# A change to a kernel

A Trainium2 kernel in Tile for eight cores. Each change is traced through the code before it is run; then its result is given, and at the end why.

## The inputs

From the reference program:

~~~python
kernel_name = 'mk_macaron_d1_jaxref_r8_72aaf0'
_drawn_inputs = setup_float32
def setup_float32(seed: int=0):
    np.random.seed(seed)
    _w = jnp.asarray
    def _L0_attn_setup():
        import jax, jax.numpy as jnp
        import numpy as np
        N_HEADS = 16
        ROPE_BASE = 10000.0
        def _rope(x):
            B, L, H, Dh = x.shape
            half = Dh // 2
            inv_freq = 1.0 / ROPE_BASE ** (jnp.arange(0, half, dtype=jnp.float32) / half)
            ang = jnp.arange(L, dtype=jnp.float32)[:, None] * inv_freq[None, :]
            cos = jnp.concatenate([jnp.cos(ang), jnp.cos(ang)], axis=-1).astype(x.dtype)
            sin = jnp.concatenate([jnp.sin(ang), jnp.sin(ang)], axis=-1).astype(x.dtype)
            cos = cos[None, :, None, :]
            sin = sin[None, :, None, :]
            x1, x2 = (x[..., :half], x[..., half:])
            rot = jnp.concatenate([-x2, x1], axis=-1)
            return x * cos + rot * sin
        key = jax.random.key(0)
        k1, k2, k3 = jax.random.split(key, 3)
        B, L, D = (2, 256, 128)
        x = jax.random.normal(k1, (B, L, D), dtype=jnp.float32)
        w_qkv = jax.random.normal(k2, (3 * D, D), dtype=jnp.float32) * D ** (-0.5)
        w_out = jax.random.normal(k3, (D, D), dtype=jnp.float32) * D ** (-0.5)
        return {'x': x, 'w_qkv': w_qkv, 'w_out': w_out}
    _L0_attn_in = _L0_attn_setup()
    def _L0_ffn_setup():
        import jax, jax.numpy as jnp
        import numpy as np
        B, S, D, E, F = (2, 256, 128, 14, 256)
        key = jax.random.key(0)
        k = jax.random.split(key, 4)
        h = jax.random.normal(k[0], (B, S, D), dtype=jnp.float32)
        router_w = jax.random.normal(k[1], (D, E), dtype=jnp.float32) * 0.02
        w1 = jax.random.uniform(k[2], (E, D, F), dtype=jnp.float32, minval=-1.0, maxval=1.0) * float(np.sqrt(6.0 / D))
        w2 = jax.random.uniform(k[3], (E, F, D), dtype=jnp.float32, minval=-1.0, maxval=1.0) * float(np.sqrt(6.0 / F))
        b1 = jnp.zeros((E, F), dtype=jnp.float32)
        b2 = jnp.zeros((E, D), dtype=jnp.float32)
        return {'h': h, 'router_w': router_w, 'w1': w1, 'b1': b1, 'w2': w2, 'b2': b2}
    _L0_ffn_in = _L0_ffn_setup()
    _d = {'L0_attn_x': _L0_attn_in['x'], 'L0_attn_w_qkv': _L0_attn_in['w_qkv'], 'L0_attn_w_out': _L0_attn_in['w_out'], 'L0_ffn_router_w': _L0_ffn_in['router_w'], 'L0_ffn_w1': _L0_ffn_in['w1'], 'L0_ffn_b1': _L0_ffn_in['b1'], 'L0_ffn_w2': _L0_ffn_in['w2'], 'L0_ffn_b2': _L0_ffn_in['b2']}
    _x0 = _d['L0_attn_x']
    _d['L0_attn_x'] = jax.random.normal(jax.random.fold_in(jax.random.key(0), 1), (4, 1024, 128), dtype=_x0.dtype)
    del _x0
    return _d
def setup_float32(seed=0):
    import zlib
    import numpy as np
    out = dict(_drawn_inputs(seed))
    spreads = {'L0_ffn_b1': (0.0, 0.711), 'L0_ffn_b2': (0.0, 0.684)}
    factors = {}
    for name, (base, spread) in spreads.items():
        noise = np.random.default_rng([zlib.crc32(name.encode()), seed]).standard_normal(out[name].shape)
        drawn = base * np.exp(spread * noise) if base else spread * noise
        out[name] = jnp.asarray(drawn.astype(out[name].dtype))
    for name, factor in factors.items():
        out[name] = (out[name] * factor).astype(out[name].dtype)
    return out
def setup_inputs():
    return {k: jnp.asarray(v).astype(jnp.bfloat16) for k, v in setup_float32(0).items()}
~~~

## The kernel

This version passes the check below.

~~~python
from functools import partial
import numpy as np
import ml_dtypes
import concourse.tile as tile
from concourse import mybir
import concourse.bass as bass
from concourse.libnrt import (
    PhysicalAddress,
    get_dma_mask_from_physical,
    logical_to_physical_core_id,
)
BF = mybir.dt.bfloat16
F32 = mybir.dt.float32
U32 = mybir.dt.uint32
AF = mybir.ActivationFunctionType
OP = mybir.AluOpType
ENG = mybir.EngineType
NE = 14
SCALE = 8.0 ** -0.5
def input_shard_spec():
    return {"L0_attn_x": (("core_a", "core_b"), "hbm", None)}
def _tables():
    p = np.arange(128)
    d = p % 8
    inv = 1.0 / 10000.0 ** (np.arange(4, dtype=np.float32) / 4.0)
    ang = np.arange(1024, dtype=np.float32)[:, None] * inv[None, :].astype(np.float32)
    perm = (4 * np.arange(128)[None, :] + np.arange(4)[:, None]).reshape(-1)
    perm = np.concatenate([perm, 512 + perm])
    c, s = np.cos(ang)[perm], np.sin(ang)[perm]
    cos = c[:, d % 4].T
    sin = s[:, d % 4].T
    tab = np.zeros((2, 128, 1024), np.float32)
    for h in range(2):
        tab[h, :, :512] = cos[:, h * 512 : h * 512 + 512]
        tab[h, :, 512:] = sin[:, h * 512 : h * 512 + 512]
    cf = np.zeros((128, 176), np.float32)
    cf[:, :14] = np.arange(14)[None, :]
    cf[:, 160:] = p[:, None] // 8 == np.arange(16)[None, :]
    cf[:, 18:22] = -0.5
    cf[:, 22] = np.e
    cf[:, 32:160] = np.eye(128)
    cb = np.eye(128).astype(np.float32)
    sel = np.zeros((NE, NE, 128), np.float32)
    for e in range(NE):
        sel[e, e, :] = 1.0
    bf = ml_dtypes.bfloat16
    blob = np.concatenate([cf.view(bf), cb.astype(bf)], axis=1)
    return tab.astype(bf), blob, sel.astype(bf)
def kernel(tc, ins, outs):
    nc = tc.nc
    x_in, out = ins["L0_attn_x"], outs[0]
    tab_np, cb_np, sel_np = _tables()
    tab_d = nc.inline_tensor(tab_np, name="rope_tab")
    cb_d = nc.inline_tensor(cb_np, name="const_bf16")
    sel_d = nc.inline_tensor(sel_np, name="const_sel")
    pid = nc.sync.partition_id()
    with (
        tc.sbuf_pool(name="const", bufs=1) as cp,
        tc.sbuf_pool(name="work", bufs=2) as wp,
        tc.sbuf_pool(name="probs", bufs=6) as prp,
        tc.psum_pool(name="ps", bufs=1) as pp,
    ):
        x0 = cp.tile([128, 4, 128], BF, name="x0")
        nc.sync.dma_start(out=x0[:], in_=x_in[0].rearrange("(p t) d -> p t d", t=4))
        cblob = cp.tile([128, 480], BF, name="cblob")
        nc.scalar.dma_start(out=cblob[:], in_=cb_d[:, :])
        w1 = cp.tile([128, NE, 256], BF, name="w1")
        nc.sync.dma_start(out=w1[:], in_=ins["L0_ffn_w1"][:, :, :].rearrange("e d f -> d e f"))
        rw = cp.tile([128, NE], BF, name="rw")
        nc.scalar.dma_start(out=rw[:], in_=ins["L0_ffn_router_w"][:, :])
        sel = cp.tile([NE, NE, 128], BF, name="sel")
        nc.scalar.dma_start(out=sel[:], in_=sel_d[:, :, :])
        bias = cp.tile([NE, 384], BF, name="bias")
        wq = cp.tile([128, 4, 128], BF, name="wq")
        nc.scalar.dma_start(
            out=wq[:, :3], in_=ins["L0_attn_w_qkv"][:, :].rearrange("(c p) d -> p c d", p=128)
        )
        nc.scalar.dma_start(out=wq[:, 3], in_=ins["L0_attn_w_out"][:, :])
        w2 = cp.tile([128, NE, 2, 128], BF, name="w2")
        nc.sync.dma_start(
            out=w2[:], in_=ins["L0_ffn_w2"][:, :, :].rearrange("e (p c) d -> p e c d", c=2)
        )
        tab = cp.tile([128, 1024], BF, name="tab")
        nc.sync.dma_start(
            out=tab[:], in_=tab_d[bass.ds(pid % 2, 1), :, :].rearrange("o p f -> p (o f)")
        )
        cf = cblob[:, :352].bitcast(F32)
        ident = cblob[:, 352:]
        identf = cf[:, 32:160]
        iota = cf[:, :NE]
        neghalf = cf[:, 18:22]
        w1v = w1[:].rearrange("d e (f c) -> d e c f", c=2)
        b1v = bias[:, :256].rearrange("e (f c) -> e c f", c=2)
        b2v = bias[:, 256:]
        warm = cp.tile([128, 512], BF, name="warm")
        nc.vector.memset(warm[:], 0.0)
        def keep_warm(k, tag="acc"):
            pz = pp.tile([128, 512], F32, tag=tag, name="pz")
            for _ in range(k):
                nc.tensor.matmul(pz[:], warm[:, :128], warm[:], start=True, stop=True)
        vaug = cp.tile([128, 8, 4, 4, 32], BF, name="vaug")
        vflat = vaug[:].rearrange("p k i (w jj) c -> p k (i w) jj c", jj=2)
        nc.gpsimd.memset(vaug[:, :4], 0.0)
        nc.vector.memset(vaug[:, 4:], 0.0)
        nc.gpsimd.dma_start(out=bias[:, :256], in_=ins["L0_ffn_b1"][:, :])
        nc.gpsimd.dma_start(out=bias[:, 256:], in_=ins["L0_ffn_b2"][:, :])
        wT = cp.tile([128, 6, 128], BF, name="wT")
        def prep_weights():
            pw = pp.tile([128, 4, 128], BF, tag="o", name="pw")
            for c in range(4):
                nc.tensor.transpose(pw[:, c], wq[:, c], ident)
            nc.scalar.copy(wT[:, :4], pw[:])
            for c in range(2):
                src = wT[:, c].rearrange("p (h t u) -> p h t u", t=2, u=4)
                dst = wT[:, 4 + c].rearrange("p (h t u) -> p h t u", t=2, u=4)
                nc.gpsimd.tensor_scalar(dst[:, :, 0], src[:, :, 1], -1.0, 1.0, op0=OP.mult, op1=OP.mult)
                nc.gpsimd.tensor_copy(dst[:, :, 1], src[:, :, 0])
        relaxed = [False]
        busy = set()
        def layernorm(xs, T):
            st = wp.tile([128, T, 6], F32, tag=f"st{T}", name="st")
            mv = wp.tile([128, T, 2], F32, tag=f"mv{T}", name="mv")
            for t in range(T):
                nc.vector.bn_stats(st[:, t], xs[:, t])
            for t in range(T):
                nc.vector.bn_aggr(mv[:, t], st[:, t])
            ve = wp.tile([128, T], F32, tag=f"ve{T}", name="ve")
            nc.vector.tensor_scalar(ve[:], mv[:, :, 1], 1e-5, None, op0=OP.add)
            rs = wp.tile([128, T], F32, tag=f"rs{T}", name="rs")
            nc.gpsimd.tensor_tensor(rs[:], ve[:], neghalf[:, :T], op=OP.pow)
            yield
            if relaxed[0]:
                yield
            h = wp.tile([128, T, 128], BF, tag=f"h{T}", name="h")
            for t in range(T):
                nc.vector.tensor_scalar(
                    h[:, t], xs[:, t], mv[:, t, 0:1], rs[:, t : t + 1], op0=OP.subtract, op1=OP.mult
                )
            return h
        def transposed(h, T, key):
            ps = pp.tile([128, T, 128], BF, tag="m", name="psT")
            for t in range(T):
                nc.tensor.transpose(ps[:, t], h[:, t], ident)
            hT = wp.tile([128, T * 128], BF, tag=f"hT{key}", name="hT", bufs=4)
            nc.vector.tensor_copy(hT[:], ps[:].rearrange("p t n -> p (t n)"))
            return hT
        def front(xs, T, use_act):
            n = T * 128
            h = yield from layernorm(xs, T)
            yield
            hT = transposed(h, T, f"f{T}")
            yield
            lg = pp.tile([128, T, 16], F32, tag="m", name="lg")
            for t in range(T):
                nc.tensor.matmul(lg[:, t, :NE], hT[:, t * 128 : t * 128 + 128], rw[:], start=True, stop=True)
            ls = wp.tile([128, T, NE], F32, tag=f"ls{T}", name="ls")
            nc.vector.tensor_copy(ls[:], lg[:, :, :NE])
            mx = wp.tile([128, T, 8], F32, tag=f"mx{T}", name="mx")
            ix = wp.tile([128, T, 8], U32, tag=f"ix{T}", name="ix")
            oh = wp.tile([128, T, NE], BF, tag=f"oh{T}", name="oh")
            for t in range(T):
                nc.vector.max(mx[:, t], ls[:, t])
            for t in range(T):
                nc.vector.max_index(ix[:, t], mx[:, t], ls[:, t])
            ixf = wp.tile([128, T], F32, tag=f"ixf{T}", name="ixf")
            nc.vector.tensor_copy(ixf[:], ix[:, :, 0])
            for t in range(T):
                nc.vector.tensor_scalar(oh[:, t], iota, ixf[:, t : t + 1], None, op0=OP.is_equal)
            yield
            if relaxed[0]:
                yield
            po = pp.tile([NE, n], BF, tag="m", name="po")
            for t in range(T):
                nc.tensor.transpose(po[:, t * 128 : t * 128 + 128], oh[:, t], ident)
            ohT = wp.tile([NE, n], BF, tag=f"ohT{T}", name="ohT", bufs=4)
            nc.vector.tensor_copy(ohT[:], po[:])
            yield
            sh = wp.tile([128, T, NE], F32, tag=f"sh{T}", name="sh")
            nc.gpsimd.tensor_tensor(
                sh[:], ls[:], mx[:, :, 0:1].to_broadcast([128, T, NE]), op=OP.subtract
            )
            ex = wp.tile([128, T, NE], F32, tag=f"ex{T}", name="ex", bufs=4)
            if use_act:
                nc.scalar.activation(ex[:], sh[:], AF.Exp)
            else:
                nc.gpsimd.tensor_tensor(
                    ex[:], cf[:, 22:23].unsqueeze(1).to_broadcast([128, T, NE]), sh[:], op=OP.pow
                )
            return hT[:], ohT[:], ex
        def gate(ex, T):
            sm = wp.tile([128, T], F32, tag=f"sm{T}", name="sm")
            nc.vector.reduce_sum(sm[:], ex[:], axis=mybir.AxisListType.X)
            gw = wp.tile([128, T], F32, tag=f"gw{T}", name="gw")
            nc.vector.reciprocal(gw[:], sm[:])
            nc.vector.tensor_scalar(gw[:], gw[:], 0.5, None, op0=OP.mult)
            return gw
        def masks_by_dma(M, ohT, T):
            n = T * 128
            dr = tc.dram_tile([NE, n], BF)
            nc.sync.dma_start(out=dr[:, :], in_=ohT)
            nc.sync.dma_start(out=M, in_=dr.unsqueeze(0).to_broadcast([128, NE, n]))
        def hidden(T, tag):
            busy.add(tag)
            return pp.tile([128, 2, T * 128], F32, tag=tag, name="hid")
        def masks(T):
            return wp.tile([128, NE, T * 128], BF, tag=f"M{T}", name="M")
        def moe_up(T, hT, ohT, M, hid, per, lead=2, by_pe=False):
            n = T * 128
            xm = wp.tile([128, NE, n], BF, tag=f"xm{T}", name="xm")
            chunks = [range(e0, min(e0 + per, NE)) for e0 in range(0, NE, per)]
            def prepare(es):
                ee = slice(es[0], es[-1] + 1)
                if by_pe:
                    pm = pp.tile([128, per, n], F32, tag="S", name="pm", bufs=2)
                    for e in es:
                        nc.tensor.matmul(pm[:, e - es[0]], sel[:, e], ohT, start=True, stop=True)
                    nc.scalar.copy(M[:, ee], pm[:, : len(es)])
                nc.vector.tensor_tensor(
                    xm[:, ee], M[:, ee], hT.unsqueeze(1).to_broadcast([128, len(es), n]), op=OP.mult
                )
            def up(es):
                for e in es:
                    for c in range(2):
                        nc.tensor.matmul(
                            hid[:, c], w1v[:, e, c], xm[:, e], start=(e == 0 and c == 0), stop=False,
                            skip_group_check=True,
                        )
            fill = by_pe and T == 2
            for k in range(min(lead, len(chunks))):
                prepare(chunks[k])
                if fill:
                    keep_warm(2 + 2 * k)
                    yield
            for k in range(len(chunks)):
                yield 1
                if k + lead < len(chunks):
                    prepare(chunks[k + lead])
                up(chunks[k])
            yield
            for c in range(2):
                nc.tensor.matmul(hid[:, c], b1v[:, c], ohT, start=False, stop=(c == 1), skip_group_check=True)
        def moe_gelu(hid, T):
            g = wp.tile([128, 2, T * 128], BF, tag=f"g{T}", name="g")
            nc.scalar.activation(g[:], hid[:], AF.Gelu)
            busy.discard("hid")
            return g
        def moe_down(xs, T, res, ohTs, exs, M, g, on_act):
            n = T * 128
            per = T // len(ohTs)
            def bias2():
                for u, ohT in enumerate(ohTs):
                    s = slice(u * per * 128, (u + 1) * per * 128)
                    a = (ohT, b2v) if T == 1 else (b2v, ohT)
                    nc.tensor.matmul(po2[:, s], *a, start=False, stop=True, skip_group_check=True)
            def gates():
                gs = [gate(ex, per) for ex in exs]
                return [gs[t // per][:, t % per : t % per + 1] for t in range(T)]
            gm = wp.tile([128, NE, 2, n], BF, tag=f"gm{T}", name="gm")
            po2 = pp.tile([128, n], F32, tag="o", name="po2")
            busy.add("o")
            step = 2 if T == 2 else 4
            chunks = [range(e0, min(e0 + step, NE)) for e0 in range(0, NE, step)]
            def masked(es):
                ee, ne = slice(es[0], es[-1] + 1), len(es)
                nc.vector.tensor_tensor(
                    gm[:, ee],
                    M[:, ee].unsqueeze(2).to_broadcast([128, ne, 2, n]),
                    g[:].unsqueeze(1).to_broadcast([128, ne, 2, n]),
                    op=OP.mult,
                )
            masked(chunks[0])
            for k, es in enumerate(chunks):
                yield 1
                if k + 1 < len(chunks):
                    masked(chunks[k + 1])
                for e in es:
                    for c in range(2):
                        first = e == 0 and c == 0
                        if T == 1:
                            nc.tensor.matmul(po2[:], gm[:, e, c], w2[:, e, c], start=first, stop=False, skip_group_check=True)
                        else:
                            nc.tensor.matmul(po2[:], w2[:, e, c], gm[:, e, c], start=first, stop=False, skip_group_check=True)
            gw = gates()
            bias2()
            if T == 1:
                nc.vector.scalar_tensor_tensor(
                    res[:, 0], po2[:], gw[0], xs[:, 0], op0=OP.mult, op1=OP.add
                )
                busy.discard("o")
                return
            yield
            oT = wp.tile([128, n], BF, tag=f"oT{T}", name="oT")
            if on_act:
                nc.scalar.copy(oT[:], po2[:])
            else:
                nc.vector.tensor_copy(oT[:], po2[:])
            busy.discard("o")
            yield
            pb = pp.tile([128, T, 128], BF, tag="m", name="pb")
            for t in range(T):
                nc.tensor.transpose(pb[:, t], oT[:, t * 128 : t * 128 + 128], ident)
            for t in range(T):
                nc.vector.scalar_tensor_tensor(
                    res[:, t], pb[:, t], gw[t], xs[:, t], op0=OP.mult, op1=OP.add
                )
        def run(g):
            while True:
                try:
                    next(g)
                except StopIteration as s:
                    return s.value
        x1 = cp.tile([128, 4, 128], F32, name="x1")
        qm = cp.tile([128, 16, 512], BF, name="qm")
        kvo = [cp.tile([128, 512], BF, name=f"kvo{g}") for g in range(2)]
        kvr = [cp.tile([128, 512], BF, name=f"kvr{g}") for g in range(2)]
        def qkv(g):
            ts = slice(2 * g, 2 * g + 2)
            h2 = yield from layernorm(x1[:, ts], 2)
            yield
            hT = transposed(h2, 2, "a")
            yield
            pq = pp.tile([128, 2, 256], F32, tag="S", name="pq", bufs=2)
            pr = pp.tile([128, 2, 256], F32, tag="S", name="pr", bufs=2)
            for rot, t in ((4, pr), (0, pq)):
                for c in range(2):
                    nc.tensor.matmul(t[:, c], wT[:, (1 - c) + rot], hT[:], start=True, stop=True)
            pv = pp.tile([128, 2, 128], F32, tag="m", name="pv")
            for t in range(2):
                nc.tensor.matmul(pv[:, t], hT[:, t * 128 : t * 128 + 128], wT[:, 2], start=True, stop=True)
            rot = pr
            if g == 0:
                rot = wp.tile([128, 2, 256], BF, tag="rot", name="rot", bufs=1)
                nc.scalar.copy(rot[:], pr[:])
            nc.scalar.copy(kvo[g][:, 256:], pv[:].rearrange("p t d -> p (t d)"))
            yield
            s = slice(g * 256, g * 256 + 256)
            cos, sin = tab[:, s], tab[:, 512 + g * 256 : 768 + g * 256]
            a = wp.tile([128, 2, 256], BF, tag="ra", name="ra")
            b = wp.tile([128, 2, 256], BF, tag="rb", name="rb")
            nc.vector.tensor_tensor(a[:], pq[:], cos.unsqueeze(1).to_broadcast([128, 2, 256]), op=OP.mult)
            nc.vector.tensor_tensor(b[:], rot[:], sin.unsqueeze(1).to_broadcast([128, 2, 256]), op=OP.mult)
            nc.vector.tensor_tensor(kvo[g][:, :256], a[:, 0], b[:, 0], op=OP.add)
            q = wp.tile([128, 256], BF, tag="q", name="q")
            nc.vector.tensor_tensor(q[:], a[:, 1], b[:, 1], op=OP.add)
            def separate(j):
                for h in range(j, 16, 4):
                    nc.vector.tensor_scalar(qm[:, h, s], q[:], cf[:, 160 + h : 161 + h], None, op0=OP.mult)
            separate(0)
            expand_v(kvo[g], 2 * g)
            exchange(g)
            expand_v(kvr[g], 2 * g + 1)
            for j in range(1, 4):
                yield
                separate(j)
        def expand_v(src, slot):
            v = src[:, 256:].rearrange("p (t iw jj d) -> p t iw jj d", t=2, iw=8, jj=2)
            for jj in range(2):
                nc.gpsimd.tensor_copy(
                    vflat[:, 2 * slot : 2 * slot + 2, :, jj, 16 * jj : 16 * jj + 8], v[:, :, :, jj]
                )
        def phys(logical):
            return PhysicalAddress.from_phys(logical_to_physical_core_id(logical))
        def hop(arm, rank):
            base = arm.logical - arm.logical % 8
            dst = phys(base + rank)
            return dst, get_dma_mask_from_physical(arm.pa.phys, dst.phys)
        def exchange(g):
            with tc.collective(
                replica_groups=[list(range(8))], shared_outs=[kvr[g][:]], sems=1, stream=f"x{g}"
            ) as cc:
                (rs,) = cc.sems
                for arm in tc.SwitchCoreId([ENG.Pool], n=128):
                    dst, mask = hop(arm, arm.logical % 8 ^ 1)
                    cc.remote_dma(
                        kvr[g][:], kvo[g][:], remote_sem=rs, pid=dst.pnc, routing_id=dst.rid,
                        dma_engine_mask=mask,
                    )
                    cc.wait_inc(rs, mask.bit_count(), acquire=[kvr[g][:]])
        def both(main, side):
            side = list(side)
            for _ in main:
                for g in list(side):
                    try:
                        next(g)
                    except StopIteration:
                        side.remove(g)
            return side
        def alternate(*gens):
            both(gens[0], gens[1:])
            for g in gens[1:]:
                run(g)
        class Result:
            def __init__(self, g):
                self.g, self.v = g, None
            def __iter__(self):
                self.v = yield from self.g
        def dummy(func):
            d = wp.tile([128, 1], F32, tag="dummy", name="dummy")
            nc.scalar.activation(d[:], cf[:, 22:23], func)
        order = tc.manual_schedule(engines={ENG.PE, ENG.Activation, ENG.DVE})
        order.__enter__()
        ts = [slice(0, 2), slice(2, 4)]
        dummy(AF.Gelu)
        keep_warm(9)
        fr = [Result(front(x0[:, ts[g]], 2, False)) for g in range(2)]
        f0, f1 = (iter(f) for f in fr)
        next(f0)
        next(f1)
        for jj in range(2):
            nc.vector.memset(vflat[:, :, :, jj, 16 * jj + 8 : 16 * jj + 9], 1.0)
        next(f0)
        next(f0)
        keep_warm(3)
        next(f1)
        next(f0)
        keep_warm(1)
        next(f1)
        keep_warm(2)
        next(f0)
        run(f0)
        hT0, ohT0, ex0 = fr[0].v
        M0, M1 = masks(2), masks(2)
        hid0 = hidden(2, "hid")
        i0 = moe_up(2, hT0, ohT0, M0[:], hid0, 4, by_pe=True)
        next(i0)
        next(f1)
        next(i0)
        next(i0)
        next(i0)
        next(f1)
        run(f1)
        hT1, ohT1, ex1 = fr[1].v
        masks_by_dma(M1[:], ohT1, 2)
        run(i0)
        g0 = moe_gelu(hid0, 2)
        prep_weights()
        d0 = moe_down(x0[:, ts[0]], 2, x1[:, ts[0]], [ohT0], [ex0], M0, g0, True)
        for _ in range(9):
            next(d0)
        hid1 = hidden(2, "acc")
        i1 = moe_up(2, hT1, ohT1, M1[:], hid1, 2)
        def second():
            g1 = moe_gelu(hid1, 2)
            dummy(AF.Exp)
            yield
            yield from moe_down(x0[:, ts[1]], 2, x1[:, ts[1]], [ohT1], [ex1], M1, g1, False)
            yield from qkv(1)
        sec = second()
        first = qkv(0)
        next(i1)
        next(i1)
        run(d0)
        next(first)
        next(i1)
        next(i1)
        next(first)
        next(first)
        next(i1)
        next(first)
        run(i1)
        next(sec)
        keep_warm(6, "o")
        next(first)
        x2 = cp.tile([128, 4, 128], F32, name="x2")
        xo = cp.tile([128, 4, 128], BF, name="xo")
        kts = []
        for g in range(2):
            for src in (kvo[g], kvr[g]):
                kts += [src[:, :128], src[:, 128:256]]
        side = []
        crowded = [False]
        def attention():
            pend = None
            accs = {}
            for t0, T, keys, key_acc, off, done in phases:
                QB = T * 128
                nk = 512 // QB
                qs = slice(t0 * 128, t0 * 128 + QB)
                for k0 in range(keys[0], keys[1], nk):
                    for j in range(4):
                        pts = []
                        for ih in range(2):
                            sp = pp.tile([128, 2, nk, QB], F32, tag="S", name="sp", bufs=2)
                            for kk in range(nk):
                                for i2 in range(2):
                                    i = ih * 2 + i2
                                    r = slice(32 * i, 32 * i + 32) if crowded[0] else slice(0, 128)
                                    nc.tensor.matmul(
                                        sp[:, i2, kk], kts[k0 + kk][r], qm[r, 4 * i + j, qs],
                                        start=True, stop=True,
                                    )
                            pt = prp.tile([128, 2, nk, QB], BF, tag="pt", name="pt")
                            nc.scalar.activation(pt[:], sp[:], AF.Exp, scale=SCALE)
                            pts.append(pt)
                            if ih == 0:
                                yield
                        if pend:
                            pend()
                        fresh = key_acc not in accs
                        if fresh:
                            accs[key_acc] = pp.tile([128, 2, QB], F32, tag="acc", name="acc")
                        a = accs[key_acc][:, :, off : off + QB]
                        end = done if k0 + nk == keys[1] and j == 3 else None
                        pend = partial(weigh, a, pts, k0, j, nk, fresh, t0, T, end)
                        yield
            pend()
        def weigh(acc, pts, k0, j, nk, fresh, t0, T, done):
            for kk in range(nk):
                for i in range(4):
                    r = slice(32 * i, 32 * i + 32)
                    nc.tensor.matmul(
                        acc[r, j // 2], vaug[:, k0 + kk, i, j], pts[i // 2][:, i % 2, kk],
                        start=fresh and kk == 0, stop=done is not None and kk == nk - 1,
                        skip_group_check=True,
                    )
            if done is not None:
                of = wp.tile([128, 2, T * 128], F32, tag=f"of{T}", name="of")
                nc.vector.tensor_copy(of[:], acc)
                side.append(chain(normalise(of, t0, T), done))
        def normalise(of, t0, T):
            yield
            pt_ = pp.tile([128, T, 2, 128], F32, tag="m", name="ptT")
            for t in range(T):
                for w in range(2):
                    nc.tensor.transpose(pt_[:, t, w], of[:, w, t * 128 : t * 128 + 128], identf)
            rc = wp.tile([128, T, 2, 8], F32, tag=f"rc{T}", name="rc")
            nc.vector.reciprocal(rc[:], pt_[:].rearrange("p t w (h c) -> p t w h c", c=16)[:, :, :, :, 8])
            ot = wp.tile([128, T, 128], BF, tag=f"ot{T}", name="ot")
            for t in range(T):
                pt5 = pt_[:, t].rearrange("p w (i jj c) -> p w i jj c", i=4, jj=2)
                o5 = ot[:, t].rearrange("p (i w jj d) -> p i w jj d", i=4, w=2, jj=2)
                rc5 = rc[:, t].rearrange("p w (i jj) -> p w i jj", jj=2)
                for w in range(2):
                    nc.vector.tensor_tensor(
                        o5[:, :, w], pt5[:, w, :, :, :8],
                        rc5[:, w].unsqueeze(3).to_broadcast([128, 4, 2, 8]), op=OP.mult,
                    )
            yield
            pa = pp.tile([128, T, 128], BF, tag="m", name="pa")
            for t in range(T):
                nc.tensor.transpose(pa[:, t], ot[:, t], ident)
            at = wp.tile([128, T, 128], BF, tag=f"at{T}", name="at")
            nc.vector.tensor_copy(at[:], pa[:])
            yield
            pj = pp.tile([128, T, 128], F32, tag="m", name="pj")
            for t in range(T):
                nc.tensor.matmul(pj[:, t], at[:, t], wT[:, 3], start=True, stop=True)
            nc.vector.tensor_tensor(x2[:, t0 : t0 + T], pj[:], x1[:, t0 : t0 + T], op=OP.add)
        class Early:
            M = hid = None
            left = 2
            ohTs, exs = [None, None], [None, None]
            def tile(self, t):
                hT, ohT, ex = yield from front(x2[:, t : t + 1], 1, True)
                self.ohTs[t], self.exs[t] = ohT, ex
                if self.M is None:
                    self.M, self.hid = masks(2), hidden(2, "hid")
                s = slice(t * 128, t * 128 + 128)
                masks_by_dma(self.M[:, :, s], ohT, 1)
                for _ in range(5):
                    yield
                yield from moe_up(1, hT, ohT, self.M[:, :, s], self.hid[:, :, s], 4)
                self.left -= 1
                if t == 0:
                    return
                yield
                while self.left:
                    yield
                g = moe_gelu(self.hid, 2)
                keep_warm(8, "o")
                yield
                yield from moe_down(x2[:, 0:2], 2, xo[:, 0:2], self.ohTs, self.exs, self.M, g, False)
                yield
                gather(0)
        early = Early()
        third = {}
        def third_up():
            hT, ohT, ex = yield from front(x2[:, 2:3], 1, True)
            M = masks(1)
            masks_by_dma(M[:], ohT, 1)
            for _ in range(5):
                yield
            hid = hidden(1, "hid")
            yield from moe_up(1, hT, ohT, M[:], hid, 4)
            third.update(hid=hid, M=M, ohT=ohT, ex=ex)
        def third_down():
            g = moe_gelu(third["hid"], 1)
            yield
            yield from moe_down(
                x2[:, 2:3], 1, xo[:, 2:3], [third["ohT"]], [third["ex"]], third["M"], g, False
            )
        def last():
            hT, ohT, ex = yield from front(x2[:, 3:4], 1, False)
            M, hid = masks(1), hidden(1, "acc")
            yield from moe_up(1, hT, ohT, M[:], hid, 8, by_pe=True)
            g = moe_gelu(hid, 1)
            yield
            yield from moe_down(x2[:, 3:4], 1, xo[:, 3:4], [ohT], [ex], M, g, False)
        def chain(*gens):
            for g in gens:
                yield from g
        allx = [cp.tile([128, 7, 256], BF, name=f"allx{p}") for p in range(2)]
        outv = out[:, :, :].rearrange("b (h p t) d -> p (b h) (t d)", h=2, t=4)
        def gather(p):
            xof = xo[:, 2 * p : 2 * p + 2].rearrange("p t d -> p (t d)")
            cols = slice(256 * p, 256 * p + 256)
            with tc.collective(
                replica_groups=[list(range(8))], shared_outs=[allx[p][:]], sems=1, stream=f"gather{p}"
            ) as cc:
                (rs,) = cc.sems
                for arm in tc.SwitchCoreId([ENG.Pool], n=128):
                    rank = arm.logical % 8
                    if rank != 0:
                        dst, mask = hop(arm, 0)
                        cc.remote_dma(
                            allx[p][:, rank - 1], xof, remote_sem=rs, pid=dst.pnc, routing_id=dst.rid,
                            dma_engine_mask=mask,
                        )
                    else:
                        cc.wait_entry_barrier(synchronizes=[])
                        base = arm.logical
                        tot = 0
                        for r in range(1, 8):
                            tot += get_dma_mask_from_physical(phys(base + r).phys, arm.pa.phys).bit_count()
                        cc.wait_inc(rs, tot, acquire=[allx[p][:]])
            if p == 0:
                nc.gpsimd.dma_start(out=outv[:, 0, cols], in_=xof)
                nc.gpsimd.dma_start(out=outv[:, 1:8, cols], in_=allx[p][:])
            else:
                nc.sync.dma_start(out=outv[:, 0, cols], in_=xof)
                nc.sync.dma_start(out=outv[:, 1:5, cols], in_=allx[p][:, :4])
                nc.scalar.dma_start(out=outv[:, 5:8, cols], in_=allx[p][:, 4:])
        relaxed[0] = True
        def blank():
            for p in range(2):
                nc.vector.memset(allx[p][:], 0.0)
                yield
        phases = [
            (0, 2, (0, 4), "a", 0, None),
            (0, 1, (4, 8), "a", 0, early.tile(0)),
            (1, 1, (4, 8), "a", 128, early.tile(1)),
            (2, 1, (0, 8), "b", 0, third_up()),
            (3, 1, (0, 8), "c", 0, last()),
        ]
        side += [first, chain(sec, blank())]
        weight = {}
        for _ in attention():
            total = 0
            for g in list(side):
                w = weight.get(id(g), 0)
                if total + w <= 1:
                    total += w
                    try:
                        weight[id(g)] = next(g) or 0
                    except StopIteration:
                        side.remove(g)
            crowded[0] = total >= 1
        relaxed[0] = False
        end = side.pop()
        alternate(end, chain(*side, third_down()))
        order.__exit__(None, None, None)
        gather(1)
~~~

## The check

Each version is built for the chip and then run in the instruction-level simulator with its race detector on. The run must end, and the outputs must be finite and agree with the reference within bounds. A version can fail by a data race, a semaphore race, a deadlock, NaN or inf, wrong values, a read of memory that it has not written, or a refusal by the build. The simulator fills memory that was never written with NaN and refuses most reads of bytes that still belong to an earlier tile. Tile gives a tile its slot at its first write; tiles of one tag take their slots in the order in which the code first writes them, while other ready work may be reordered; a deadlock over slots is found when the kernel is built. The race detector takes semaphore waits and drains, with what follows from them, as order. Queue order serves between TensorE's matmuls and transposes, except in the row-tile case below; on another engine it does not order a compute instruction's write after an earlier compute instruction's read, whatever the distance. It also counts as data races, when nothing orders them, two engines on one PSUM bank and 32-partition quadrant, reads included; two matmuls from different row tiles of one tiling mode into one bank and quadrant; and two Pool instructions in which different Q7 cores both read or both write the same 16 partitions, the cores being counted from each operand's start partition. A wait on an engine's compute instruction covers its earlier compute instructions. Most reads of SBUF or PSUM bytes last written under another tensor's name are refused, padding included.

## Change 1, to the kernel above

~~~diff
--- before.py
+++ after.py
@@ -17,6 +17,7 @@
 ENG = mybir.EngineType
 NE = 14
 SCALE = 8.0 ** -0.5
+SAFE = 64.0
 def input_shard_spec():
     return {"L0_attn_x": (("core_a", "core_b"), "hbm", None)}
 def _tables():
@@ -44,7 +45,8 @@
     for e in range(NE):
         sel[e, e, :] = 1.0
     bf = ml_dtypes.bfloat16
-    blob = np.concatenate([cf.view(bf), cb.astype(bf)], axis=1)
+    blk = p[:, None] // 8 == p[None, :] // 8
+    blob = np.concatenate([cf.view(bf), cb.astype(bf), blk.astype(bf)], axis=1)
     return tab.astype(bf), blob, sel.astype(bf)
 def kernel(tc, ins, outs):
     nc = tc.nc
@@ -62,7 +64,7 @@
     ):
         x0 = cp.tile([128, 4, 128], BF, name="x0")
         nc.sync.dma_start(out=x0[:], in_=x_in[0].rearrange("(p t) d -> p t d", t=4))
-        cblob = cp.tile([128, 480], BF, name="cblob")
+        cblob = cp.tile([128, 608], BF, name="cblob")
         nc.scalar.dma_start(out=cblob[:], in_=cb_d[:, :])
         w1 = cp.tile([128, NE, 256], BF, name="w1")
         nc.sync.dma_start(out=w1[:], in_=ins["L0_ffn_w1"][:, :, :].rearrange("e d f -> d e f"))
@@ -85,7 +87,8 @@
             out=tab[:], in_=tab_d[bass.ds(pid % 2, 1), :, :].rearrange("o p f -> p (o f)")
         )
         cf = cblob[:, :352].bitcast(F32)
-        ident = cblob[:, 352:]
+        ident = cblob[:, 352:480]
+        blk = cblob[:, 480:]
         identf = cf[:, 32:160]
         iota = cf[:, :NE]
         neghalf = cf[:, 18:22]
@@ -313,6 +316,7 @@
         qm = cp.tile([128, 16, 512], BF, name="qm")
         kvo = [cp.tile([128, 512], BF, name=f"kvo{g}") for g in range(2)]
         kvr = [cp.tile([128, 512], BF, name=f"kvr{g}") for g in range(2)]
+        qs = {}
         def qkv(g):
             ts = slice(2 * g, 2 * g + 2)
             h2 = yield from layernorm(x1[:, ts], 2)
@@ -342,6 +346,7 @@
             nc.vector.tensor_tensor(kvo[g][:, :256], a[:, 0], b[:, 0], op=OP.add)
             q = wp.tile([128, 256], BF, tag="q", name="q")
             nc.vector.tensor_tensor(q[:], a[:, 1], b[:, 1], op=OP.add)
+            qs[g] = q
             def separate(j):
                 for h in range(j, 16, 4):
                     nc.vector.tensor_scalar(qm[:, h, s], q[:], cf[:, 160 + h : 161 + h], None, op0=OP.mult)
@@ -519,6 +524,8 @@
                 side.append(chain(normalise(of, t0, T), done))
         def normalise(of, t0, T):
             yield
+            while not settled:
+                yield
             pt_ = pp.tile([128, T, 2, 128], F32, tag="m", name="ptT")
             for t in range(T):
                 for w in range(2):
@@ -546,6 +553,9 @@
             for t in range(T):
                 nc.tensor.matmul(pj[:, t], at[:, t], wT[:, 3], start=True, stop=True)
             nc.vector.tensor_tensor(x2[:, t0 : t0 + T], pj[:], x1[:, t0 : t0 + T], op=OP.add)
+            nc.vector.copy_predicated(
+                x2[:, t0], unsafe[:].to_broadcast([128, 128]), x2s[:, t0]
+            )
         class Early:
             M = hid = None
             left = 2
@@ -572,6 +582,97 @@
                 yield from moe_down(x2[:, 0:2], 2, xo[:, 0:2], self.ohTs, self.exs, self.M, g, False)
                 yield
                 gather(0)
+        bound = cp.tile([128, 6], F32, name="bound")
+        unsafe = cp.tile([128, 1], U32, name="unsafe")
+        x2s = cp.tile([128, 4, 128], F32, name="x2s")
+        ones = cp.tile([128, 128], BF, name="ones")
+        nc.gpsimd.memset(x2s[:], 0.0)
+        nc.gpsimd.memset(ones[:], 1.0)
+        def norms(a, b, cols):
+            sq = wp.tile([128, 2, 256], BF, tag="sq", name="sq")
+            for n, src in enumerate((a, b)):
+                nc.gpsimd.tensor_tensor(sq[:, n], src, src, op=OP.mult)
+            yield
+            yield
+            yield
+            ps = pp.tile([128, 2, 256], F32, tag="m", name="psn")
+            nc.tensor.matmul(ps[:].rearrange("p n c -> p (n c)"), blk, sq[:].rearrange("p n c -> p (n c)"), start=True, stop=True)
+            nc.vector.reduce_max(cols, ps[:], axis=mybir.AxisListType.X)
+            yield
+        def guard():
+            b2 = bound[:].rearrange("p (a b) -> p a b", b=2)
+            while 0 not in qs:
+                yield
+            yield from norms(qs[0][:], kvo[0][:, :256], b2[:, 0])
+            while 1 not in qs:
+                yield
+            for _ in range(2):
+                yield
+            yield from norms(qs[1][:], kvo[1][:, :256], b2[:, 1])
+            yield from norms(kvr[0][:, :256], kvr[1][:, :256], b2[:, 2])
+            m2 = wp.tile([128, 2], F32, tag="m2", name="m2")
+            nc.vector.tensor_tensor(m2[:], bound[:, 0:2], bound[:, 2:4], op=OP.max)
+            m1 = wp.tile([128, 1], F32, tag="m1", name="m1")
+            nc.vector.reduce_max(m1[:], bound[:, 4:6], axis=mybir.AxisListType.X)
+            nc.vector.tensor_tensor(m1[:], m1[:], m2[:, 1:2], op=OP.max)
+            nc.vector.tensor_tensor(m1[:], m1[:], m2[:, 0:1], op=OP.mult)
+            ok = wp.tile([128, 1], BF, tag="ok", name="ok")
+            nc.vector.tensor_scalar(ok[:], m1[:], (SAFE / SCALE) ** 2, None, op0=OP.is_le)
+            yield
+            yield
+            pc = pp.tile([128, 1], F32, tag="m", name="pc")
+            nc.tensor.matmul(pc[:], ones[:], ok[:], start=True, stop=True)
+            nc.vector.tensor_scalar(unsafe[:], pc[:], 127.5, None, op0=OP.is_lt)
+            for _ in range(3):
+                yield
+            flag = nc.values_load(
+                unsafe[0:1, 0:1], engines=[ENG.PE, ENG.Activation, ENG.DVE], min_val=0, max_val=1
+            )
+            yield
+            with tc.If(flag):
+                for t in range(4):
+                    exact(t)
+            settled.append(True)
+        settled = []
+        def exact(t):
+            q = slice(t * 128, t * 128 + 128)
+            sums = wp.tile([128, 16], F32, tag="sums", name="sums")
+            av = wp.tile([128, 16, 8], F32, tag="av", name="av")
+            for h in range(16):
+                i, j = h // 4, h % 4
+                sp = pp.tile([128, 4, 256], F32, tag="S", name="spx", bufs=2)
+                for n, src in enumerate((kvo[0], kvr[0], kvo[1], kvr[1])):
+                    nc.tensor.matmul(sp[:, n], qm[:, h, q], src[:, :256], start=True, stop=True)
+                mx = wp.tile([128, 1], F32, tag="mxx", name="mxx")
+                nc.vector.reduce_max(mx[:], sp[:].rearrange("p n c -> p (n c)"), axis=mybir.AxisListType.X)
+                nc.vector.tensor_scalar(mx[:], mx[:], -SCALE, None, op0=OP.mult)
+                pr = prp.tile([128, 8, 128], BF, tag="pt", name="prx")
+                nc.scalar.activation(
+                    pr[:].rearrange("p k c -> p (k c)"), sp[:].rearrange("p n c -> p (n c)"), AF.Exp,
+                    bias=mx[:], scale=SCALE, accum_out=sums[:, h : h + 1],
+                )
+                pT = pp.tile([128, 8, 128], BF, tag="S", name="pTx", bufs=2)
+                for k in range(8):
+                    nc.tensor.transpose(pT[:, k], pr[:, k], ident)
+                pc = prp.tile([128, 8, 128], BF, tag="pt", name="pcx")
+                nc.vector.tensor_copy(pc[:], pT[:])
+                po = pp.tile([128, 8], F32, tag="m", name="pox")
+                for k in range(8):
+                    c = 16 * (j % 2)
+                    nc.tensor.matmul(po[:], pc[:, k], vaug[:, k, i, j, c : c + 8], start=k == 0, stop=k == 7)
+                nc.vector.tensor_copy(av[:, h], po[:])
+            nc.vector.reciprocal(sums[:], sums[:])
+            o = wp.tile([128, 16, 8], BF, tag="ox", name="ox")
+            nc.vector.tensor_tensor(
+                o[:], av[:], sums[:].unsqueeze(2).to_broadcast([128, 16, 8]), op=OP.mult
+            )
+            pa = pp.tile([128, 128], BF, tag="m", name="pax")
+            nc.tensor.transpose(pa[:], o[:].rearrange("p h d -> p (h d)"), ident)
+            at = wp.tile([128, 128], BF, tag="atx", name="atx")
+            nc.vector.tensor_copy(at[:], pa[:])
+            pj = pp.tile([128, 128], F32, tag="m", name="pjx")
+            nc.tensor.matmul(pj[:], at[:], wT[:, 3], start=True, stop=True)
+            nc.vector.tensor_tensor(x2s[:, t], pj[:], x1[:, t], op=OP.add)
         early = Early()
         third = {}
         def third_up():
@@ -642,7 +743,7 @@
             (2, 1, (0, 8), "b", 0, third_up()),
             (3, 1, (0, 8), "c", 0, last()),
         ]
-        side += [first, chain(sec, blank())]
+        side += [first, chain(sec, blank()), guard()]
         weight = {}
         for _ in attention():
             total = 0
~~~

### Trace

1. The hunks in order.
 - `SAFE` is a constant; `blk` is a 128x128 block-diagonal matrix appended to the blob.
 - `cblob` grows from 480 to 608 columns; `ident` becomes `352:480`, `blk` `480:`.
 - `qs` keeps each group's `q` tile (tag "q").
 - `normalise` spins on `settled`, then adds a `copy_predicated` into `x2[:, t0]`.
 - New constant tiles: `bound`, `unsafe`, `x2s`, `ones`, the last two memset on Pool.
 - `norms` and `guard` use "sq", PSUM tag "m", and a `values_load` with `tc.If`.
 - `exact` uses PSUM tags "S" and "m", SBUF tag "pt" and small tiles.
 - `guard()` joins `side`.

2. Blob shape: 176 F32 columns are 352 bf16 columns; 352+128+128 = 608, matching the tile. `cf.view(bf)` and both slices agree. `ident` stays 128 wide.

3. Does `qs` collide with another name? `attention` assigns its own local `qs = slice(...)`, while `qkv` and `guard` use the outer dictionary. Tag "q" has two buffers and two tiles, so keeping both alive until `norms` reads them costs no slot.

4. When does `guard` advance? Before attention `first` is advanced five times; the fifth passes `qs[g] = q`, so `qs[0]` exists at step 1. Steps 1 to 4 run the first `norms`. `sec` has seven weighted yields, two more, then with `relaxed` true the `qkv(1)` yields; it sets `qs[1]` about step 15. `guard` follows `sec` in the list and yields 0, so `total + w <= 1` never blocks it.

5. From step 15: two yields, then squares at 17 and matmul at 20, squares at 21 and matmul at 24, `ok` at 25, `pc` at 27, `values_load` at 30, the If at 31. Attention yields 16+8+8+16+16 = 64 times, so `settled` is filled well inside the loop. The first `normalise` appears near step 26 and spins until 31; the spin ends. At most two "of1" tiles wait by then, and that tag has two buffers.

6. Does the delay upset tag "hid", which has one buffer? `early.tile(0)` begins `front` near 34 and `moe_up` near 46; `tile(1)` reaches `moe_gelu` in the high fifties. `third_up` cannot start before about step 51 plus three `normalise` yields, seven in `front` and five more, so its first "hid" write falls near 67, after that gelu. If the early chain is unfinished when attention ends, `chain(*side, third_down())` finishes it first. `side.pop()` still takes the last appended chain.

7. PSUM space: "S" holds two 4 KiB slots, four banks; "acc", "o", "m" and "hid" take one each, eight in all. `spx` is 4x256x4 = 4096 bytes, each matmul filling 1 KiB inside a bank. `pTx` is 2048 bytes, `psn` 2 KiB, `pc`, `pox`, `pax`, `pjx` smaller. No slot grows.

8. Can "m" deadlock? `psn` is written by PE and read by `reduce_max` in one step, and `pc` by `tensor_scalar` in one step. The older users (`psT`, `pv`, `lg`, `po`, `ptT`, `pa`, `pj`, `pb`) also finish their reads between yields. No holder spans a yield.

9. "S" and "pt" at step 31: the attention is at its odd yield, so `sp` has already been given its exp. Three "pt" tiles live on (two in `pend`, one current), leaving three of six; `exact` needs two per head, released head by head. `pr` and `pc` are 2048 bytes like `pt`. Its PE, ACT and DVE instructions depend only on earlier ones.

10. Engines: `norms` multiplies SBUF tiles on Pool, with PSUM untouched. `reduce_max` and the comparison take one PSUM input on DVE. The Trainium skill's PSUM page allows VectorE any-dtype PSUM reads and says that GpSimd cannot reach PSUM; both hold. All new Pool operands start at partition 0, so cores keep their own 16 partitions.

11. First reads: `x2s` is wholly memset before any `copy_predicated`. `ones` is memset. `bound` columns 0:2, 2:4 and 4:6 are filled by three `reduce_max` calls of [128,2]; all six precede `m2` and `m1`. `unsafe` is written on 128 partitions before `values_load` and its broadcast read. `kvr` is acquired by `cc.wait_inc(..., acquire=[kvr[g][:]])` before `norms` reads it. `qm` is complete by about step 18.

12. Cross-engine cycle: PE's `values_load` waits for DVE, which waits for PE's `psn` and Pool's squares, which wait for the exchange. The exchange needs DVE work from step 15, earlier in every queue. Each core sends before `wait_inc`, and phase 1 attention needs the same `kvr`. No instruction waits on a later one.

13. Values: squares summed per head by `blk` give |q|² and |k|², up to some tens with unit-scale projections of 8 features. The threshold is (64/0.3536)² = 32768, and a product near a thousand is far below. Then `ok` is 1, `pc` is 128, `128 < 127.5` is false, `unsafe` is 0: the If is skipped and `copy_predicated` leaves `x2` alone. The maxima are ordered q, k in both local calls, and the remote call holds two k columns, as `m1` and `m2` use them.

14. Does the If body involve an engine without the flag? `exact` uses only `nc.tensor`, `nc.vector` and `nc.scalar`, the three in `engines=[ENG.PE, ENG.Activation, ENG.DVE]`. How `tc.If` takes a bare value under `manual_schedule` is not settled by the printed lines; the flag has bounds 0 and 1.

15. PSUM races: `crowded` can make 32-row matmuls, but `sp[:, i2]` strides 2 KiB, so row tiles 0 and 1 write different banks, and the guard's outputs sit in "m". The open "acc" group is not touched by `exact`. SBUF grows about 7 KiB over a total near 187 KiB, under 208.

16. Nothing certain was found. The riskiest new access is the conditional write of `x2s` and the predicated read after it; the full memset of `x2s` and the three-engine flag close it. The residual risk is the build's handling of the If inside the manual order. The forecast is a pass.

Verdict before the run: it passes the check (chance of passing: 74 in 100).

### Result

The version deadlocked.

~~~text
concourse.bass_interp.DeadlockException: Deadlock detected!
Tile prx_1622 (needed by I-1611, BassTileConditionalBlock from kernel.py::632) is waiting for a slot of tag 'pt' of pool 'probs' (bufs=6); only 3 of that tag's slots are held (by pt_1559, pt_1570, pt_1609), but this control-flow block can't start until as many are free as its body uses.
If the tiles on a line above must be live at the same time, raise bufs= for their tag or give some of them another tag.
Core 0, ins I-3645, InstMatmult from kernel.py::532 deadlocked waiting for instruction I-1611, BassTileConditionalBlock from kernel.py::632 to start in instruction I-3645
Core 0, ins I-3645, InstMatmult from kernel.py::532 deadlocked waiting for instruction I-3642, InstMatmult from kernel.py::674 to start in instruction I-3645
Core 0, ins I-3646, InstMatmult from kernel.py::532 deadlocked waiting for instruction I-3642, InstMatmult from kernel.py::674 to start in instruction I-3646
Core 0, ins I-3646, InstMatmult from kernel.py::532 deadlocked waiting for instruction I-3645, InstMatmult from kernel.py::532 to start in instruction I-3646
Core 0, ins I-3648, InstReciprocal from kernel.py::534 deadlocked waiting for instruction I-3645, InstMatmult from kernel.py::532 to complete in instruction I-3648
Core 0, ins I-3648, InstReciprocal from kernel.py::534 deadlocked waiting for instruction I-3646, InstMatmult from kernel.py::532 to complete in instruction I-3648
Core 0, ins I-3648, InstReciprocal from kernel.py::534 deadlocked waiting for instruction I-1611, BassTileConditionalBlock from kernel.py::632 to start in instruction I-3648
Core 0, ins I-3648, InstReciprocal from kernel.py::534 deadlocked waiting for instruction I-3642, InstMatmult from kernel.py::674 to start in instruction I-3648
Core 0, ins I-3650, InstTensorTensor from kernel.py::541 deadlocked waiting for instruction I-3645, InstMatmult from kernel.py::532 to complete in instruction I-3650
[cut]
~~~

## Trying a fix

The first lines name the fault: `prx`, first written inside the `tc.If(flag)` block, wants tag "pt" while three of six slots are held. Those are the two `pt` tiles in `pend` and the current one at the `ih == 0` yield. Their `weigh` matmuls come later than the block in the manual order. `exact(t)` runs four times, with 16 heads and two tiles each: 128 tiles rotate through "pt". The block must see all the slots that its body uses free beforehand, likely six. The change's two `tag="pt"` lines in `exact` set this off; releases head by head do not help. The listed later matmuls wait behind the block; the list is cut. A repair needs slots nobody holds there. "gm1" has two 3584-byte slots, first needed by later `moe_down` calls with T == 1, and costs no new SBUF.

~~~diff
--- before.py
+++ after.py
@@ -647,5 +647,5 @@
                 nc.vector.reduce_max(mx[:], sp[:].rearrange("p n c -> p (n c)"), axis=mybir.AxisListType.X)
                 nc.vector.tensor_scalar(mx[:], mx[:], -SCALE, None, op0=OP.mult)
-                pr = prp.tile([128, 8, 128], BF, tag="pt", name="prx")
+                pr = wp.tile([128, 8, 128], BF, tag="gm1", name="prx")
                 nc.scalar.activation(
                     pr[:].rearrange("p k c -> p (k c)"), sp[:].rearrange("p n c -> p (n c)"), AF.Exp,
@@ -655,5 +655,5 @@
                 for k in range(8):
                     nc.tensor.transpose(pT[:, k], pr[:, k], ident)
-                pc = prp.tile([128, 8, 128], BF, tag="pt", name="pcx")
+                pc = wp.tile([128, 8, 128], BF, tag="gm1", name="pcx")
                 nc.vector.tensor_copy(pc[:], pT[:])
                 po = pp.tile([128, 8], F32, tag="m", name="pox")
~~~

No "gm1" tile is alive at the block, and its 2048-byte tiles fit the 3584-byte slots, so the SBUF total does not grow. The body's "S" and "m" tiles also find their slots released, because every earlier `sp` has its exp and every "m" tile its reader before the block; "acc" is not used inside. The remaining risk is a fault that the deadlock hid: the conditional inside the manual order, or the predicated copy. A pass is the likelier result. Chance of passing: 72 in 100.

The patched version passed the check.

The pass confirms that moving both tiles off "pt" cures the fault; it leaves open how many slots the block demanded and whether `exact` is ever taken, and the patched version was not run on a chip. The try's "two 3584-byte slots" is false: "gm1" holds 14·2·128 bf16 values, 7168 bytes, so the tiles still fit. The guard stays whole; `gm` tiles now share slots with the body.

## Why change 1 failed

The message supplies the rule: a control-flow block "can't start until as many are free as its body uses", counted per tag. With three slots of "pt" held, the demand exceeded three, although a head uses only two such tiles.

Before the change no control-flow block drew on "pt". The `weigh` matmuls, emitted by `pend()`, could release each slot in turn, and six slots were enough for the rotation.

On a chip. The build stops while the instructions are being ordered, so no program exists and nothing reaches a chip.

The trace in hindsight. Step 9 stood at the right place with the right count: "leaving three of six; `exact` needs two per head, released head by head". It assumed that slots inside the conditional are claimed one tile at a time. Its closing claim, that the PE, ACT and DVE instructions of `exact` "depend only on earlier ones", is also false once slots are counted. The `pend` that it counted was the clue.

Step 12, "No instruction waits on a later one", is thus false; it followed data dependencies and omitted slot releases. Step 16's three-engine flag and memset of `x2s` do not touch this fault, and its residual doubt about "the build's handling of the If" named no tag.

Step 13 forecast that the If is skipped, but the build fails whatever the flag would be. The pass of the patched version does not show whether the flag is ever set.

To carry over. When a conditional block is inserted into a manually ordered stream, check each tag its body uses against slots still held at its start. If their releasing readers come after the block on an engine it occupies, peak use inside the body is not a sufficient count.
